# A change to a kernel

A Trainium2 kernel in Tile. Each change is traced through the code before it is run; then its result is given, and at the end why.

## The inputs

The reference program's inputs, by name, type and shape:

~~~text
r_batch_user: int32 [16384, 69]
r_batch_label: int32 [16384, 1]
L0_rec_emb: float32 [100001, 96]
L0_rec_W1: float32 [384, 64]
L0_rec_b1: float32 [64]
L0_rec_a1: float32 [64]
L0_rec_W2: float32 [64, 16]
L0_rec_b2: float32 [16]
L0_rec_W3: float32 [16, 1]
L0_rec_b3: float32 [1]
L0_rec_Wf1: float32 [1056, 200]
L0_rec_bf1: float32 [200]
L0_rec_af1: float32 [200]
L0_rec_Wf2: float32 [200, 80]
L0_rec_bf2: float32 [80]
L0_rec_af2: float32 [80]
L0_rec_Wf3: float32 [80, 1]
L0_rec_bf3: float32 [1]
L0_rec_window: float32 [10, 69]
~~~

## The kernel

This version passes the check below.

~~~python
from contextlib import ExitStack
import numpy as np
import concourse.bass as bass
import concourse.tile as tile
from concourse import mybir
from concourse._compat import with_exitstack
from concourse.masks import make_identity
F32 = mybir.dt.float32
I32 = mybir.dt.int32
AF = mybir.ActivationFunctionType
ALU = mybir.AluOpType
PSUM = bass.MemoryType.PSUM
P = 128
B, F, E, G = 16384, 69, 96, 10
ITEM_NUM = 100000
H1, H2 = 64, 16
D1, D2 = 200, 80
DH = D1 // 2
BLK = 512
NBLK = B // BLK
FM = 64
NTAIL = F - FM
NS = BLK // FM
NMAIN = BLK // NS
NCH = NMAIN + NTAIL
NQ = BLK // P
NT = NCH * 4
NCOL = NT + NQ
NPAIR = NBLK * NCH // 2
S_DICE = float(1.0 / np.sqrt(1.0 + 1e-9))
S_BN = float(1.0 / np.sqrt(1.0 + 1e-5))
POOL_LAG = 8
EARLY = 3 * NMAIN // 4
class Pack:
    def __init__(self, **shapes):
        self.places, self.width = {}, 0
        for name, (row, n, m) in shapes.items():
            self.places[name] = slice(row, row + n), slice(self.width, self.width + m)
            self.width += m
    def of(self, tile, name):
        p, c = self.places[name]
        return tile[p, c]
    def fill(self, **values):
        t = np.zeros((P, self.width), np.float32)
        for name, v in values.items():
            p, c = self.places[name]
            t[p, c] = v
        return t
NEAR = Pack(
    W1=(0, E, 4 * H1),
    b1=(E, 1, H1),
    a1=(0, P, 1),
    W2T=(0, H2, 2 * H1),
    W3=(0, H2, 1),
    b2=(0, H2, 1),
    b3=(0, P, 1),
    wtile=(0, P, 2 * G),
)
FAR = Pack(
    wrow=(0, E, NTAIL * G),
    Wf1=(0, E, (G + 1) * D1),
    Wf2=(0, DH, 2 * D2),
    Wf3=(0, D2, 1),
    bf1=(0, DH, 2),
    af1=(0, DH, 2),
    bf2=(0, D2, 1),
    af2=(0, D2, 1),
    bf3=(0, P, 1),
)
@with_exitstack
def rec_kernel(
    ctx: ExitStack,
    tc: tile.TileContext,
    idx: bass.AP,
    emb: bass.AP,
    rows: bass.AP,
    near: bass.AP,
    far: bass.AP,
    out: bass.AP,
):
    nc = tc.nc
    const = ctx.enter_context(tc.tile_pool(name="const", bufs=1))
    ipool = ctx.enter_context(tc.tile_pool(name="ipool", bufs=2))
    upool = ctx.enter_context(tc.tile_pool(name="upool", bufs=14))
    tpool = ctx.enter_context(tc.tile_pool(name="tpool", bufs=5))
    hpool = ctx.enter_context(tc.tile_pool(name="hpool", bufs=3))
    ypool = ctx.enter_context(tc.tile_pool(name="ypool", bufs=8))
    rpool = ctx.enter_context(tc.tile_pool(name="rpool", bufs=2))
    bpool = ctx.enter_context(tc.tile_pool(name="bpool", bufs=2))
    xpool = ctx.enter_context(tc.tile_pool(name="xpool", bufs=1))
    def by_field(ap):
        return ap.rearrange("e (s o) -> e s o", o=1).to_broadcast([ap.shape[0], NS, FM])
    def load_ids(n):
        t = ipool.tile([P, 2, NCOL], I32, tag="ids", name=f"ids{n}")
        nc.sync.dma_start(out=t.rearrange("p b n -> p (b n)"), in_=idx[n // 2])
        return {n: t[:, 0, :], n + 1: t[:, 1, :]}
    ids = load_ids(0)
    wn = const.tile([P, NEAR.width], F32, name="wn")
    nc.sync.dma_start(out=wn, in_=near)
    wf = const.tile([P, FAR.width], F32, name="wf")
    nc.scalar.dma_start(out=wf, in_=far)
    ident = const.tile([P, P], F32, name="ident")
    make_identity(nc, ident)
    w1 = NEAR.of(wn, "W1").rearrange("e (k h) -> e k h", h=H1)
    Cq = const.tile([E + 1, H1], F32, name="Cq")
    nc.vector.tensor_add(Cq[0:E, :], w1[:, 0, :], w1[:, 2, :])
    nc.vector.tensor_copy(Cq[E : E + 1], NEAR.of(wn, "b1"))
    Wp = w1[:, 3, :]
    As = [const.tile([P, NMAIN // 4, H1], F32, name=f"A{i}") for i in range(2)]
    nc.vector.tensor_sub(As[0][0:E, 0, :], w1[:, 1, :], w1[:, 2, :])
    nc.vector.tensor_copy(As[0][0:E, 1:, :], As[0][0:E, 0:1, :].to_broadcast([E, NMAIN // 4 - 1, H1]))
    nc.vector.tensor_copy(As[1][0:E], As[0][0:E])
    A = As[0][0:E, 0, :]
    uTs = [[const.tile([P, 512], F32, name=f"uT{v}_{i}") for i in range(3)] for v in range(4)]
    def ones():
        for i in range(3):
            for v in range(4):
                nc.vector.tensor_copy(
                    uTs[v][i][E:P, :].rearrange("e (s f) -> e s f", f=FM),
                    by_field(ident[E:P, E + v * NS : E + (v + 1) * NS]),
                )
    qTs = []
    for i in range(2):
        t = const.tile([E + 1, BLK], F32, name=f"qT{i}")
        nc.vector.memset(t[E : E + 1, :], 1.0)
        qTs.append(t)
    a1c = NEAR.of(wn, "a1")
    na1c = const.tile([P, 1], F32, name="na1c")
    nc.vector.tensor_scalar(na1c, a1c, -1.0, 1.0, ALU.mult, ALU.add)
    w3 = NEAR.of(wn, "W3")
    w3b = const.tile([H2, E], F32, name="w3b")
    nc.vector.tensor_copy(w3b, w3.to_broadcast([H2, E]))
    b2m = const.tile([H2, P], F32, name="b2m")
    nc.vector.tensor_copy(b2m, NEAR.of(wn, "b2").to_broadcast([H2, P]))
    v2 = const.tile([P, 32], F32, name="v2")
    nc.vector.memset(v2, 0.0)
    vrep = const.tile([P, E], F32, name="vrep")
    bb = const.tile([P, 1], F32, name="bb")
    R = NEAR.of(wn, "wtile")
    wr = FAR.of(wf, "wrow").rearrange("e (f g) -> e f g", g=G)
    wf1 = FAR.of(wf, "Wf1").rearrange("e (k n) -> e k n", n=D1)
    wf2 = FAR.of(wf, "Wf2").rearrange("e (k n) -> e k n", n=D2)
    wf3 = FAR.of(wf, "Wf3")
    bf1c = [FAR.of(wf, "bf1")[:, i : i + 1] for i in range(2)]
    af1c = [FAR.of(wf, "af1")[:, i : i + 1] for i in range(2)]
    bf2c = FAR.of(wf, "bf2")
    af2c = FAR.of(wf, "af2")
    bf3c = FAR.of(wf, "bf3")
    res = const.tile([P, NBLK * NQ], F32, name="res")
    def dice_weights(b, a, name):
        sb, sa, sna = (const.tile(list(b.shape), F32, name=f"{name}_{k}") for k in range(3))
        nc.vector.tensor_scalar_mul(sb, b, S_BN * S_DICE)
        nc.vector.tensor_scalar_mul(sa, a, S_BN)
        nc.vector.tensor_scalar(sna, a, -S_BN, S_BN, ALU.mult, ALU.add)
        return sb, sa, sna
    dice1 = [dice_weights(b, a, f"dice1_{i}") for i, (b, a) in enumerate(zip(bf1c, af1c))]
    dice2 = dice_weights(bf2c, af2c, "dice2")
    with tc.tile_pool(name="prep_ps", bufs=1, space=PSUM) as pps:
        pv = pps.tile([P, E], F32, name="pv")
        nc.tensor.matmul(pv, NEAR.of(wn, "W2T"), w3b, start=True, stop=True)
        nc.vector.tensor_copy(vrep, pv)
        for i in range(2):
            nc.vector.tensor_copy(v2[i * H1 : (i + 1) * H1, i : i + 1], pv[i * H1 : (i + 1) * H1, 0:1])
        pb = pps.tile([P, 1], F32, name="pb")
        nc.tensor.matmul(pb, b2m, w3, start=True, stop=True)
        nc.vector.tensor_add(bb, pb, NEAR.of(wn, "b3"))
    ps_tr = ctx.enter_context(tc.tile_pool(name="ps_tr", bufs=2, space=PSUM))
    ps_h = ctx.enter_context(tc.tile_pool(name="ps_h", bufs=2, space=PSUM))
    ps_x = ctx.enter_context(tc.tile_pool(name="ps_x", bufs=2, space=PSUM))
    ps_acc = ctx.enter_context(tc.tile_pool(name="ps_acc", bufs=1, space=PSUM))
    ps_m = ctx.enter_context(tc.tile_pool(name="ps_m", bufs=1, space=PSUM))
    V = const.tile([E, NTAIL, D1], F32, name="V")
    def tail_weights(f):
        nc.vector.tensor_scalar_mul(V[:, f, :], wf1[:, 0, :], wr[:, f, 0:1])
        for g in range(1, G):
            nc.vector.scalar_tensor_tensor(
                V[:, f, :], wf1[:, g, :], wr[:, f, g : g + 1], V[:, f, :], ALU.mult, ALU.add
            )
    def gather(table, dst, index):
        nc.gpsimd.indirect_dma_start(
            out=dst,
            out_offset=None,
            in_=table,
            in_offset=bass.IndirectOffsetOnAxis(ap=index, axis=0),
        )
    def chunk(c):
        n, k = divmod(c, NCH)
        if n == NBLK - 1 and k >= EARLY:
            k = NMAIN + k - EARLY if k < EARLY + NTAIL else k - NTAIL
        return n, k
    def head_gather(n):
        q = bpool.tile([P, NQ, E], F32, tag="q", name=f"q{n}")
        for k in range(NQ):
            gather(emb, q[:, k, :], ids[n][:, NT + k : NT + k + 1])
        return q
    def head_turn(n, q):
        pq = ps_x.tile([E, BLK], F32, tag="x", name=f"pq{n}")
        for k in range(NQ):
            nc.tensor.transpose(pq[:, k * P : (k + 1) * P], q[:, k, :], ident)
        nc.vector.tensor_copy(qTs[n % 2][0:E, 0:BLK], pq)
    def head_rows(n):
        for h in range(2):
            pc = ps_x.tile([P, NMAIN // 8, H1], F32, tag="x", name=f"pc{n}_{h}")
            for k in range(NMAIN // 8):
                x = (h * NMAIN // 8 + k) * 4 * NS
                nc.tensor.matmul(pc[E:P, k, :], qTs[n % 2][:, x : x + 4 * NS], Cq, start=True, stop=True)
            nc.scalar.copy(As[n % 2][E:P, h * NMAIN // 8 : (h + 1) * NMAIN // 8, :], pc[E:P])
    turns = [0] * 4
    def room(k):
        v = k % 4 if k < NMAIN else turns.index(min(turns))
        turns[v] += 1
        return uTs[v][turns[v] % len(uTs[v])]
    def fetch(i):
        u = upool.tile([P, 8, E], F32, tag="u", name=f"u{i}")
        uT = []
        quT = tpool.tile([E, 2, 512], F32, tag="quT", name=f"quT{i}")
        for j in range(2):
            n, k = chunk(2 * i + j)
            ptr = ps_tr.tile([E, 512], F32, tag="tr", name=f"ptr{i}_{j}")
            for t in range(4):
                gather(rows, u[:, 4 * j + t, :], ids[n][:, 4 * k + t : 4 * k + t + 1])
                nc.tensor.transpose(ptr[:, t * P : (t + 1) * P], u[:, 4 * j + t, :], ident)
            q = qTs[n % 2][0:E]
            if k < NMAIN:
                nc.vector.tensor_tensor(
                    quT[:, j, :].rearrange("e (s f) -> e s f", f=FM),
                    ptr.rearrange("e (s f) -> e s f", f=FM),
                    by_field(q[:, k * NS : (k + 1) * NS]),
                    ALU.mult,
                )
            else:
                nc.vector.tensor_tensor(quT[:, j, :], ptr, q[:, 0:BLK], ALU.mult)
            uT.append(room(k))
            nc.scalar.copy(uT[j][0:E], ptr)
        return u, uT, quT
    def hidden(i, uT, quT):
        ph = ps_h.tile([P, 512], F32, tag="h", name=f"ph{i}")
        places = [chunk(2 * i + j) for j in range(2)]
        sums = [ph[j * H1 : (j + 1) * H1, :] for j in range(2)]
        for (n, k), p in zip(places, sums):
            if k >= NMAIN:
                nc.tensor.matmul(p, Cq, qTs[n % 2], start=True, stop=False)
        for j, ((n, k), p) in enumerate(zip(places, sums)):
            if k < NMAIN:
                nc.tensor.matmul(p, As[n % 2][:, k // 4, :], uT[j], start=True, stop=False)
            else:
                nc.tensor.matmul(p, A, uT[j][0:E], start=False, stop=False)
        for j, p in enumerate(sums):
            nc.tensor.matmul(p, Wp, quT[:, j, :], start=False, stop=True)
        y = ypool.tile([P, 512], F32, tag="y", name=f"y{i}")
        nc.scalar.activation(y, ph, AF.Sigmoid, scale=S_DICE)
        nc.scalar.activation(y, y, AF.Identity, bias=a1c, scale=na1c)
        nc.vector.tensor_mul(y, ph, y)
        return y
    def attend_rows(b, ys):
        pr = ps_x.tile([P, 512], F32, tag="x", name=f"prow{b}")
        for k, y in enumerate(ys):
            nc.tensor.matmul(pr[32 * k : 32 * (k + 1), :], v2, y, start=True, stop=True)
        row = rpool.tile([P, 512], F32, tag="row", name=f"row{b}")
        nc.scalar.copy(row, pr)
        return row
    def attend_tail(i, j, y, uT):
        n, k = chunk(2 * i + j)
        pa = ps_x.tile([E, 512], F32, tag="x", name=f"pa{i}_{j}")
        nc.tensor.matmul(pa, vrep[j * H1 : (j + 1) * H1, :], y[j * H1 : (j + 1) * H1, :], start=True, stop=True)
        nc.vector.scalar_tensor_tensor(pres[n][:, k - NMAIN, :], pa, bb[0:E], uT[j][0:E], ALU.add, ALU.mult)
    def spread(b, row):
        pt = ps_x.tile([P, 4, 4, 32], F32, tag="x", name=f"patt{b}")
        for t in range(4):
            nc.tensor.transpose(pt[:, t].rearrange("p k j -> p (k j)"), row[:, t * P : (t + 1) * P], ident)
        rw = rpool.tile([P, 16, 2, 2 * G], F32, tag="rw", name=f"rw{b}")
        for j in range(2):
            nc.vector.scalar_tensor_tensor(
                rw[:, :, j, :],
                pt.rearrange("p t k j -> p (t k) j")[:, :, j : j + 1].to_broadcast([P, 16, 2 * G]),
                bb,
                R.rearrange("p (o g) -> p o g", o=1).to_broadcast([P, 16, 2 * G]),
                ALU.add,
                ALU.mult,
            )
        return rw
    def pool(i, u, rw):
        todo = [(j, *chunk(2 * i + j)) for j in range(2)]
        todo = [(j, n, k) for j, n, k in todo if k < NMAIN]
        if not todo:
            return
        pa = ps_acc.tile([E, 2, NS, G], F32, tag="acc", name=f"acc{i}")
        for j, n, k in todo:
            for t in range(4):
                nc.tensor.matmul(
                    pa[:, j, 2 * t : 2 * t + 2, :].rearrange("e n g -> e (n g)"),
                    u[:, 4 * j + t, :],
                    rw[:, 4 * t + i % 4, j, :],
                    start=True,
                    stop=True,
                )
        if len(todo) == 2:
            _, n, k = todo[0]
            nc.vector.tensor_copy(
                pooled[n][:, :, k * NS : (k + 2) * NS].rearrange("e g s -> e s g"),
                pa.rearrange("e j s g -> e (j s) g"),
            )
        else:
            j, n, k = todo[0]
            nc.vector.tensor_copy(
                pooled[n][:, :, k * NS : (k + 1) * NS].rearrange("e g s -> e s g"), pa[:, j]
            )
    def dice(x, g, p, b, weights):
        sb, sa, sna = weights
        nc.scalar.activation(g, p, AF.Sigmoid, bias=sb, scale=S_BN * S_DICE)
        nc.scalar.activation(g, g, AF.Identity, bias=sa, scale=sna)
        nc.vector.scalar_tensor_tensor(x, p, b, g, ALU.add, ALU.mult)
    KTOP = G + 1 + NTAIL
    def top1(n, cols, h, part, p1):
        if part == 0:
            p1 = ps_m.tile([DH, BLK], F32, tag="m", name=f"p1_{n}_{h}_{cols.start}")[:, cols]
        for k in range(part * KTOP // 4, (part + 1) * KTOP // 4):
            if k <= G:
                w, x = wf1[:, k], pooled[n][:, k, cols] if k < G else qTs[n % 2][0:E, cols]
            else:
                w, x = V[:, k - G - 1], pres[n][:, k - G - 1, cols]
            nc.tensor.matmul(p1, w[:, h * DH : (h + 1) * DH], x, start=(k == 0), stop=(k == KTOP - 1))
        if part < 3:
            return p1
        g1 = xpool.tile([DH, BLK], F32, tag="g1", name=f"g1_{n}_{h}_{cols.start}")[:, cols]
        dice(x1s[n][:, h, cols], g1, p1, bf1c[h], dice1[h])
    def top2(n, cols):
        x2 = xpool.tile([D2, BLK], F32, tag="x2", name=f"x2_{n}_{cols.start}")[:, cols]
        g2 = xpool.tile([DH, BLK], F32, tag="g1", name=f"g2_{n}_{cols.start}")[0:D2, cols]
        p2 = ps_m.tile([D2, BLK], F32, tag="m", name=f"p2_{n}_{cols.start}")[:, cols]
        for i in range(2):
            nc.tensor.matmul(p2, wf2[:, i, :], x1s[n][:, i, cols], start=(i == 0), stop=(i == 1))
        dice(x2, g2, p2, bf2c, dice2)
        return x2
    def top3(n, cols, x2):
        k0, k1 = cols.start // P, cols.stop // P
        p3 = ps_m.tile([P, k1 - k0], F32, tag="m", name=f"p3_{n}_{cols.start}")
        for k in range(k1 - k0):
            nc.tensor.matmul(p3[:, k : k + 1], x2[:, k * P : (k + 1) * P], wf3, start=True, stop=True)
        nc.vector.tensor_scalar(res[:, n * NQ + k0 : n * NQ + k1], p3, bf3c, None, ALU.add)
    def store():
        p4 = ps_m.tile([NBLK * NQ, P], F32, tag="m", name="p4")
        nc.tensor.transpose(p4, res, ident)
        r = xpool.tile([NBLK * NQ, P], F32, tag="g1", name="r")
        nc.vector.tensor_copy(r, p4)
        nc.sync.dma_start(out=out.rearrange("(m p) o -> m (p o)", p=P), in_=r)
    pooled, pres, x1s, x2s, qs, us, hs, ys, bands, rws, p1s = ({} for _ in range(11))
    def top_steps(n, cols):
        def half(h, part):
            if n not in x1s:
                x1s[n] = xpool.tile([DH, 2, BLK], F32, tag="x1", name=f"x1_{n}")
            p1s[n] = top1(n, cols, h, part, p1s.get(n))
        steps = [lambda h=h, part=part: half(h, part) for h in range(2) for part in range(4)]
        steps.append(lambda: x2s.__setitem__(n, top2(n, cols)))
        steps.append(lambda: top3(n, cols, x2s.pop(n)))
        return steps
    plan = {}
    def at(step, work):
        plan.setdefault(step, []).append(work)
    for n in range(NBLK):
        first, end = n * NCH // 2, ((n + 1) * NCH - 1) // 2
        if n > 0:
            if n % 2 == 0:
                at(first - 24, lambda n=n: ids.update(load_ids(n)))
            at(first - 14, lambda n=n: qs.__setitem__(n, head_gather(n)))
            at(first - 11, lambda n=n: head_turn(n, qs.pop(n)))
            at(first - 9, lambda n=n: head_rows(n))
        if n < NBLK - 1:
            for s, work in enumerate(top_steps(n, slice(0, BLK))):
                at(end + POOL_LAG + 4 + s, work)
        else:
            for s, work in enumerate(top_steps(n, slice(0, BLK // 2))):
                at(NPAIR - 7 + s, work)
            for s, work in enumerate(top_steps(n, slice(BLK // 2, BLK))):
                at(end + POOL_LAG + 1 + s, work)
    for f in range(NTAIL):
        at(2 + 2 * f, lambda f=f: tail_weights(f))
    with tc.manual_schedule():
        qs[0] = head_gather(0)
        head_turn(0, qs.pop(0))
        head_rows(0)
        ones()
        for i in range(NPAIR + POOL_LAG + 16):
            if 0 <= i - POOL_LAG < NPAIR and i - POOL_LAG in us:
                k = i - POOL_LAG
                pool(k, us.pop(k), rws[k // 4])
            if 0 <= i - 3 < NPAIR and (i - 3) % 4 == 3:
                b = (i - 3) // 4
                bands[b] = attend_rows(b, [ys[4 * b + k] for k in range(4)])
            if 0 <= i - 3 < NPAIR:
                k = i - 3
                uT = hs.pop(k)[0]
                for j in range(2):
                    if chunk(2 * k + j)[1] >= NMAIN:
                        attend_tail(k, j, ys[k], uT)
            if 0 <= i - 4 < NPAIR and (i - 4) % 4 == 3:
                b = (i - 4) // 4
                rws[b] = spread(b, bands.pop(b))
                for k in range(4):
                    ys.pop(4 * b + k)
            if 0 <= i - 2 < NPAIR:
                ys[i - 2] = hidden(i - 2, *hs[i - 2])
            if i == NPAIR - 1:
                for k in range(i - 7, i - 3):
                    pool(k, us.pop(k), rws[k // 4])
            if i < NPAIR:
                for j in range(2):
                    n, k = chunk(2 * i + j)
                    if n not in pooled:
                        pooled[n] = bpool.tile([E, G, BLK], F32, tag="pooled", name=f"pooled{n}")
                        pres[n] = xpool.tile([E, NTAIL, BLK], F32, tag="pre", name=f"pre{n}")
                u, uT, quT = fetch(i)
                us[i], hs[i] = u, (uT, quT)
            for work in plan.pop(i, []):
                work()
        store()
    assert not plan
def kernel(**inputs):
    import concourse.bacc as bacc
    from concourse.bass_utils import run_bass_kernel_spmd
    x = {k.removeprefix("L0_rec_").removeprefix("r_"): np.asarray(v) for k, v in inputs.items()}
    user = x["batch_user"].reshape(NBLK, BLK, F)
    main = user[:, :, :FM].reshape(NBLK, NMAIN * 4, P).transpose(0, 2, 1)
    tail = user[:, :, FM:].reshape(NBLK, NQ, P, NTAIL).transpose(0, 2, 3, 1).reshape(NBLK, P, NTAIL * NQ)
    labels = x["batch_label"].reshape(NBLK, NQ, P).transpose(0, 2, 1)
    window = x["window"]
    wtile = np.zeros((2, FM, 2, G), np.float32)
    for n in range(2):
        wtile[n, :, n, :] = window[:, :FM].T
    ids = np.concatenate([main, tail, labels], axis=2)
    def side_by_side(a, n):
        return a.reshape(n, -1, a.shape[1]).transpose(1, 0, 2).reshape(-1, n * a.shape[1])
    arrays = {
        "idx": ids.reshape(NBLK // 2, 2, P, NCOL).transpose(0, 2, 1, 3).reshape(NBLK // 2, P, 2 * NCOL),
        "emb": x["emb"],
        "rows": np.concatenate([x["emb"][:ITEM_NUM], np.zeros((1, E), np.float32)], axis=0),
        "near": NEAR.fill(
            W1=side_by_side(x["W1"], 4),
            b1=x["b1"],
            a1=np.tile(x["a1"], 2)[:, None],
            W2T=np.tile(x["W2"].T, 2),
            W3=x["W3"],
            b2=x["b2"][:, None],
            b3=x["b3"],
            wtile=wtile.reshape(P, 2 * G),
        ),
        "far": FAR.fill(
            wrow=window[:, FM:].T.reshape(-1),
            Wf1=side_by_side(x["Wf1"], G + 1),
            Wf2=side_by_side(x["Wf2"], 2),
            Wf3=x["Wf3"],
            bf1=x["bf1"].reshape(2, DH).T,
            af1=x["af1"].reshape(2, DH).T,
            bf2=x["bf2"][:, None],
            af2=x["af2"][:, None],
            bf3=x["bf3"],
        ),
    }
    arrays = {f"in_{k}": np.ascontiguousarray(v) for k, v in arrays.items()}
    nc = bacc.Bacc("TRN2", target_bir_lowering=False, num_devices=1)
    args = [
        nc.dram_tensor(k, v.shape, mybir.dt.from_np(v.dtype), kind="ExternalInput").ap() for k, v in arrays.items()
    ]
    out = nc.dram_tensor("out_0", (B, 1), F32, kind="ExternalOutput").ap()
    with tile.TileContext(nc) as tc:
        rec_kernel(tc, *args, out)
    r = run_bass_kernel_spmd(nc, [arrays], core_ids=[0])
    return r.results[0]["out_0"]
~~~

## The check

Each version is built for the chip and then run in the instruction-level simulator with its race detector on. The run must end, and the outputs must be finite and agree with the reference within bounds. A version can fail by a data race, a semaphore race, a deadlock, NaN or inf, wrong values, a read of memory that it has not written, or a refusal by the build. The simulator fills memory that was never written with NaN and refuses most reads of bytes that still belong to an earlier tile. Tile gives a tile its slot at its first write; tiles of one tag take their slots in the order in which the code first writes them, while other ready work may be reordered; a deadlock over slots is found when the kernel is built.

## Change 1, to the kernel above

~~~diff
--- before.py
+++ after.py
@@ -30,7 +30,7 @@
 S_DICE = float(1.0 / np.sqrt(1.0 + 1e-9))
 S_BN = float(1.0 / np.sqrt(1.0 + 1e-5))
 POOL_LAG = 8
-EARLY = 3 * NMAIN // 4
+CLOSE = 8
 class Pack:
     def __init__(self, **shapes):
         self.places, self.width = {}, 0
@@ -82,19 +82,19 @@
     const = ctx.enter_context(tc.tile_pool(name="const", bufs=1))
     ipool = ctx.enter_context(tc.tile_pool(name="ipool", bufs=2))
     upool = ctx.enter_context(tc.tile_pool(name="upool", bufs=14))
-    tpool = ctx.enter_context(tc.tile_pool(name="tpool", bufs=5))
+    tpool = ctx.enter_context(tc.tile_pool(name="tpool", bufs=4))
     hpool = ctx.enter_context(tc.tile_pool(name="hpool", bufs=3))
-    ypool = ctx.enter_context(tc.tile_pool(name="ypool", bufs=8))
+    ypool = ctx.enter_context(tc.tile_pool(name="ypool", bufs=6))
     rpool = ctx.enter_context(tc.tile_pool(name="rpool", bufs=2))
     bpool = ctx.enter_context(tc.tile_pool(name="bpool", bufs=2))
     xpool = ctx.enter_context(tc.tile_pool(name="xpool", bufs=1))
     def by_field(ap):
         return ap.rearrange("e (s o) -> e s o", o=1).to_broadcast([ap.shape[0], NS, FM])
     def load_ids(n):
-        t = ipool.tile([P, 2, NCOL], I32, tag="ids", name=f"ids{n}")
-        nc.sync.dma_start(out=t.rearrange("p b n -> p (b n)"), in_=idx[n // 2])
-        return {n: t[:, 0, :], n + 1: t[:, 1, :]}
-    ids = load_ids(0)
+        t = ipool.tile([P, NCOL], I32, tag="ids", name=f"ids{n}")
+        nc.sync.dma_start(out=t, in_=idx[n])
+        return t
+    ids = {0: load_ids(0)}
     wn = const.tile([P, NEAR.width], F32, name="wn")
     nc.sync.dma_start(out=wn, in_=near)
     wf = const.tile([P, FAR.width], F32, name="wf")
@@ -185,8 +185,8 @@
         )
     def chunk(c):
         n, k = divmod(c, NCH)
-        if n == NBLK - 1 and k >= EARLY:
-            k = NMAIN + k - EARLY if k < EARLY + NTAIL else k - NTAIL
+        if n == NBLK - 1:
+            k = (k - NTAIL) % NCH
         return n, k
     def head_gather(n):
         q = bpool.tile([P, NQ, E], F32, tag="q", name=f"q{n}")
@@ -210,11 +210,13 @@
         v = k % 4 if k < NMAIN else turns.index(min(turns))
         turns[v] += 1
         return uTs[v][turns[v] % len(uTs[v])]
-    def fetch(i):
+    def fetch(i, between=None):
         u = upool.tile([P, 8, E], F32, tag="u", name=f"u{i}")
         uT = []
         quT = tpool.tile([E, 2, 512], F32, tag="quT", name=f"quT{i}")
         for j in range(2):
+            if j == 1 and between:
+                between()
             n, k = chunk(2 * i + j)
             ptr = ps_tr.tile([E, 512], F32, tag="tr", name=f"ptr{i}_{j}")
             for t in range(4):
@@ -252,34 +254,40 @@
         nc.scalar.activation(y, y, AF.Identity, bias=a1c, scale=na1c)
         nc.vector.tensor_mul(y, ph, y)
         return y
-    def attend_rows(b, ys):
-        pr = ps_x.tile([P, 512], F32, tag="x", name=f"prow{b}")
-        for k, y in enumerate(ys):
-            nc.tensor.matmul(pr[32 * k : 32 * (k + 1), :], v2, y, start=True, stop=True)
-        row = rpool.tile([P, 512], F32, tag="row", name=f"row{b}")
+    def attend_rows(b, n):
+        pr = ps_x.tile([P, 512], F32, tag="x", name=f"prow{b}")[0 : 32 * n]
+        for k in range(n):
+            nc.tensor.matmul(pr[32 * k : 32 * (k + 1), :], v2, ys[b + k], start=True, stop=True)
+        row = rpool.tile([P, 512], F32, tag="row", name=f"row{b}")[0 : 32 * n]
         nc.scalar.copy(row, pr)
-        return row
+        bands[b] = row
     def attend_tail(i, j, y, uT):
         n, k = chunk(2 * i + j)
         pa = ps_x.tile([E, 512], F32, tag="x", name=f"pa{i}_{j}")
         nc.tensor.matmul(pa, vrep[j * H1 : (j + 1) * H1, :], y[j * H1 : (j + 1) * H1, :], start=True, stop=True)
         nc.vector.scalar_tensor_tensor(pres[n][:, k - NMAIN, :], pa, bb[0:E], uT[j][0:E], ALU.add, ALU.mult)
-    def spread(b, row):
-        pt = ps_x.tile([P, 4, 4, 32], F32, tag="x", name=f"patt{b}")
+    def spread(b, n):
+        row = bands.pop(b)
+        pt = ps_x.tile([P, 4, n, 32], F32, tag="x", name=f"patt{b}")
         for t in range(4):
-            nc.tensor.transpose(pt[:, t].rearrange("p k j -> p (k j)"), row[:, t * P : (t + 1) * P], ident)
-        rw = rpool.tile([P, 16, 2, 2 * G], F32, tag="rw", name=f"rw{b}")
+            nc.tensor.transpose(
+                pt[:, t].rearrange("p k j -> p (k j)"), row[:, t * P : (t + 1) * P], ident[0 : 32 * n, 0 : 32 * n]
+            )
+        rw = rpool.tile([P, 16, 2, 2 * G], F32, tag="rw", name=f"rw{b}")[:, 0 : 4 * n]
         for j in range(2):
             nc.vector.scalar_tensor_tensor(
                 rw[:, :, j, :],
-                pt.rearrange("p t k j -> p (t k) j")[:, :, j : j + 1].to_broadcast([P, 16, 2 * G]),
+                pt.rearrange("p t k j -> p (t k) j")[:, :, j : j + 1].to_broadcast([P, 4 * n, 2 * G]),
                 bb,
-                R.rearrange("p (o g) -> p o g", o=1).to_broadcast([P, 16, 2 * G]),
+                R.rearrange("p (o g) -> p o g", o=1).to_broadcast([P, 4 * n, 2 * G]),
                 ALU.add,
                 ALU.mult,
             )
-        return rw
-    def pool(i, u, rw):
+        for k in range(n):
+            rws[b + k] = rw[:, k::n]
+            ys.pop(b + k)
+    def pool(i):
+        u, rw = us.pop(i), rws.pop(i)
         todo = [(j, *chunk(2 * i + j)) for j in range(2)]
         todo = [(j, n, k) for j, n, k in todo if k < NMAIN]
         if not todo:
@@ -290,7 +298,7 @@
                 nc.tensor.matmul(
                     pa[:, j, 2 * t : 2 * t + 2, :].rearrange("e n g -> e (n g)"),
                     u[:, 4 * j + t, :],
-                    rw[:, 4 * t + i % 4, j, :],
+                    rw[:, t, j, :],
                     start=True,
                     stop=True,
                 )
@@ -315,10 +323,12 @@
         if part == 0:
             p1 = ps_m.tile([DH, BLK], F32, tag="m", name=f"p1_{n}_{h}_{cols.start}")[:, cols]
         for k in range(part * KTOP // 4, (part + 1) * KTOP // 4):
-            if k <= G:
-                w, x = wf1[:, k], pooled[n][:, k, cols] if k < G else qTs[n % 2][0:E, cols]
+            if k < NTAIL:
+                w, x = V[:, k], pres[n][:, k, cols]
+            elif k == NTAIL:
+                w, x = wf1[:, G], qTs[n % 2][0:E, cols]
             else:
-                w, x = V[:, k - G - 1], pres[n][:, k - G - 1, cols]
+                w, x = wf1[:, k - NTAIL - 1], pooled[n][:, k - NTAIL - 1, cols]
             nc.tensor.matmul(p1, w[:, h * DH : (h + 1) * DH], x, start=(k == 0), stop=(k == KTOP - 1))
         if part < 3:
             return p1
@@ -338,12 +348,18 @@
         for k in range(k1 - k0):
             nc.tensor.matmul(p3[:, k : k + 1], x2[:, k * P : (k + 1) * P], wf3, start=True, stop=True)
         nc.vector.tensor_scalar(res[:, n * NQ + k0 : n * NQ + k1], p3, bf3c, None, ALU.add)
-    def store():
-        p4 = ps_m.tile([NBLK * NQ, P], F32, tag="m", name="p4")
-        nc.tensor.transpose(p4, res, ident)
-        r = xpool.tile([NBLK * NQ, P], F32, tag="g1", name="r")
+    def store(n):
+        p4 = ps_m.tile([n, P], F32, tag="m", name="p4")
+        nc.tensor.transpose(p4, res[:, 0:n], ident)
+        r = xpool.tile([n, P], F32, tag="g1", name="r")
         nc.vector.tensor_copy(r, p4)
-        nc.sync.dma_start(out=out.rearrange("(m p) o -> m (p o)", p=P), in_=r)
+        nc.sync.dma_start(out=out[0 : n * P].rearrange("(m p) o -> m (p o)", p=P), in_=r)
+    def top3_last(x2):
+        p3 = ps_m.tile([1, P], F32, tag="m", name="p3_last")
+        nc.tensor.matmul(p3, wf3, x2, start=True, stop=True)
+        r = xpool.tile([1, P], F32, tag="r1", name="r1")
+        nc.vector.tensor_scalar(r, p3, bf3c[0:1], None, ALU.add)
+        nc.sync.dma_start(out=out[B - P :].rearrange("p o -> o p"), in_=r)
     pooled, pres, x1s, x2s, qs, us, hs, ys, bands, rws, p1s = ({} for _ in range(11))
     def top_steps(n, cols):
         def half(h, part):
@@ -352,68 +368,91 @@
             p1s[n] = top1(n, cols, h, part, p1s.get(n))
         steps = [lambda h=h, part=part: half(h, part) for h in range(2) for part in range(4)]
         steps.append(lambda: x2s.__setitem__(n, top2(n, cols)))
-        steps.append(lambda: top3(n, cols, x2s.pop(n)))
+        if n * BLK + cols.stop < B:
+            steps.append(lambda: top3(n, cols, x2s.pop(n)))
+        else:
+            steps.append(lambda: top3_last(x2s.pop(n)))
         return steps
+    def rows_of(b, n):
+        return lambda: attend_rows(b, n)
+    def spread_of(b, n):
+        return lambda: spread(b, n)
+    def pool_of(k):
+        return lambda: pool(k)
+    def hidden_of(k):
+        return lambda: ys.__setitem__(k, hidden(k, *hs[k]))
+    def tails_of(k):
+        def work():
+            uT = hs.pop(k)[0]
+            for j in range(2):
+                if chunk(2 * k + j)[1] >= NMAIN:
+                    attend_tail(k, j, ys[k], uT)
+        return work
+    def fetch_of(k, between=()):
+        def work():
+            for j in range(2):
+                n = chunk(2 * k + j)[0]
+                if n not in pooled:
+                    pooled[n] = bpool.tile([E, G, BLK], F32, tag="pooled", name=f"pooled{n}")
+                    pres[n] = xpool.tile([E, NTAIL, BLK], F32, tag=f"pre{n == NBLK - 1}", name=f"pre{n}")
+            u, uT, quT = fetch(k, lambda: [w() for w in between])
+            us[k], hs[k] = u, (uT, quT)
+        return work
     plan = {}
-    def at(step, work):
-        plan.setdefault(step, []).append(work)
+    def at(step, *work):
+        plan.setdefault(step, []).extend(work)
+    close = NPAIR - CLOSE
+    for i in range(close):
+        if i >= POOL_LAG:
+            at(i, pool_of(i - POOL_LAG))
+        if i >= 3 and (i - 3) % 4 == 3:
+            at(i, rows_of(i - 6, 4))
+        if i >= 3:
+            at(i, tails_of(i - 3))
+        if i >= 4 and (i - 4) % 4 == 3:
+            at(i, spread_of(i - 7, 4))
+        if i >= 2:
+            at(i, hidden_of(i - 2))
+        at(i, fetch_of(i))
+    c = close
+    at(c, pool_of(c - 8), pool_of(c - 7), tails_of(c - 3), hidden_of(c - 2), fetch_of(c))
+    at(c + 1, pool_of(c - 6), pool_of(c - 5), tails_of(c - 2), hidden_of(c - 1), fetch_of(c + 1))
+    at(c + 2, rows_of(c - 4, 4), tails_of(c - 1), hidden_of(c), spread_of(c - 4, 4), pool_of(c - 4), fetch_of(c + 2))
+    at(c + 3, pool_of(c - 3), pool_of(c - 2), hidden_of(c + 1), fetch_of(c + 3, [hidden_of(c + 2)]))
+    at(c + 4, pool_of(c - 1), fetch_of(c + 4, [hidden_of(c + 3)]))
+    at(c + 5, rows_of(c, 4), spread_of(c, 4), pool_of(c), fetch_of(c + 5, [hidden_of(c + 4)]))
+    at(c + 6, pool_of(c + 1), pool_of(c + 2), fetch_of(c + 6, [hidden_of(c + 5)]))
+    at(c + 7, pool_of(c + 3), rows_of(c + 4, 2), fetch_of(c + 7, [spread_of(c + 4, 2), hidden_of(c + 6)]))
     for n in range(NBLK):
         first, end = n * NCH // 2, ((n + 1) * NCH - 1) // 2
         if n > 0:
-            if n % 2 == 0:
-                at(first - 24, lambda n=n: ids.update(load_ids(n)))
+            at(first - 20, lambda n=n: ids.__setitem__(n, load_ids(n)))
             at(first - 14, lambda n=n: qs.__setitem__(n, head_gather(n)))
             at(first - 11, lambda n=n: head_turn(n, qs.pop(n)))
             at(first - 9, lambda n=n: head_rows(n))
         if n < NBLK - 1:
             for s, work in enumerate(top_steps(n, slice(0, BLK))):
                 at(end + POOL_LAG + 4 + s, work)
-        else:
-            for s, work in enumerate(top_steps(n, slice(0, BLK // 2))):
-                at(NPAIR - 7 + s, work)
-            for s, work in enumerate(top_steps(n, slice(BLK // 2, BLK))):
-                at(end + POOL_LAG + 1 + s, work)
     for f in range(NTAIL):
         at(2 + 2 * f, lambda f=f: tail_weights(f))
+    quarter = [top_steps(NBLK - 1, slice(r * P, (r + 1) * P)) for r in range(NQ)]
+    for s in range(10):
+        at(c - 4 + s // 3, quarter[0][s])
+        at(c + s // 3, quarter[1][s])
+    d = NPAIR
+    at(d, pool_of(c + 4), hidden_of(c + 7), pool_of(c + 5), *quarter[2][0:4], rows_of(c + 6, 2), *quarter[2][4:8])
+    at(d, spread_of(c + 6, 2), quarter[2][8], *quarter[3][0:1])
+    at(d, pool_of(c + 6), pool_of(c + 7))
+    at(d, quarter[2][9], lambda: store(B // P - 1))
+    at(d, *quarter[3][1:])
     with tc.manual_schedule():
         qs[0] = head_gather(0)
         head_turn(0, qs.pop(0))
         head_rows(0)
         ones()
-        for i in range(NPAIR + POOL_LAG + 16):
-            if 0 <= i - POOL_LAG < NPAIR and i - POOL_LAG in us:
-                k = i - POOL_LAG
-                pool(k, us.pop(k), rws[k // 4])
-            if 0 <= i - 3 < NPAIR and (i - 3) % 4 == 3:
-                b = (i - 3) // 4
-                bands[b] = attend_rows(b, [ys[4 * b + k] for k in range(4)])
-            if 0 <= i - 3 < NPAIR:
-                k = i - 3
-                uT = hs.pop(k)[0]
-                for j in range(2):
-                    if chunk(2 * k + j)[1] >= NMAIN:
-                        attend_tail(k, j, ys[k], uT)
-            if 0 <= i - 4 < NPAIR and (i - 4) % 4 == 3:
-                b = (i - 4) // 4
-                rws[b] = spread(b, bands.pop(b))
-                for k in range(4):
-                    ys.pop(4 * b + k)
-            if 0 <= i - 2 < NPAIR:
-                ys[i - 2] = hidden(i - 2, *hs[i - 2])
-            if i == NPAIR - 1:
-                for k in range(i - 7, i - 3):
-                    pool(k, us.pop(k), rws[k // 4])
-            if i < NPAIR:
-                for j in range(2):
-                    n, k = chunk(2 * i + j)
-                    if n not in pooled:
-                        pooled[n] = bpool.tile([E, G, BLK], F32, tag="pooled", name=f"pooled{n}")
-                        pres[n] = xpool.tile([E, NTAIL, BLK], F32, tag="pre", name=f"pre{n}")
-                u, uT, quT = fetch(i)
-                us[i], hs[i] = u, (uT, quT)
+        for i in range(NPAIR + 1):
             for work in plan.pop(i, []):
                 work()
-        store()
     assert not plan
 def kernel(**inputs):
     import concourse.bacc as bacc
@@ -431,7 +470,7 @@
     def side_by_side(a, n):
         return a.reshape(n, -1, a.shape[1]).transpose(1, 0, 2).reshape(-1, n * a.shape[1])
     arrays = {
-        "idx": ids.reshape(NBLK // 2, 2, P, NCOL).transpose(0, 2, 1, 3).reshape(NBLK // 2, P, 2 * NCOL),
+        "idx": ids,
         "emb": x["emb"],
         "rows": np.concatenate([x["emb"][:ITEM_NUM], np.zeros((1, E), np.float32)], axis=0),
         "near": NEAR.fill(
~~~

### Trace

1. Hunks in order.
   - `EARLY` goes and `CLOSE = 8` arrives.
   - `tpool` 5 to 4 and `ypool` 8 to 6.
   - `load_ids` loads one block as `[P, NCOL]`.
   - `chunk` puts the last block's five tail chunks first.
   - `fetch` gains `between`.
   - `attend_rows` and `spread` take group sizes, and they and `pool` keep state in `bands`, `rws`, `ys`, `us` (tags `x`, `row`, `rw`, `acc`).
   - `top1` sums tails first, then the label, then `pooled` (tag `m`).
   - `store(n)` writes the first n rows (tags `m`, `g1`), and `top3_last` writes the last 128 outputs (tags `m`, `r1`).
   - The loop becomes `plan`, with a hand-written close and four quarter tops. `pre` gets two tags.
   - The host passes `ids` unpaired.

2. Constants: NBLK = 32, NMAIN = 64, NTAIL = 5, NCH = 69, NQ = 4, NCOL = 280, NPAIR = 1104, c = 1096, KTOP = 16.

3. `k = (k - NTAIL) % NCH`: raw 0..4 give 64..68 and raw 5..68 give 0..63, so it is a permutation. Block 31 begins at chunk 2139, which is pair 1069, j = 1. Pair 1072 holds k = 0, 1 and pair 1103 holds 62, 63. In `pool`, a pair with two main chunks has consecutive k within one block. For even blocks the pair that crosses carries a tail chunk in j = 0, so it takes the single branch.

4. ids: block n loads at first-20. For n = 1, first = 34 and the step is 14, which is not negative. The gather of its labels is at step 20. With two slots, block n+2's load comes after block n's fetches in code order. Host `ids` has shape [32, 128, 280], and `idx[n]` is [128, 280], matching `t`. Closed.

5. Steady loop. Step 6 runs rows_of(0, 4) with ys 0..3, the last written at step 5. Step 7 runs spread_of(0, 4), and step 8 runs pool(0), which pops `rws[0]`. `rw[:, k::n]` with n = 4 selects 4t+k, the old index. `y` holds at most four or five live tiles against six slots, because rows precede the next `hidden`. `quT` lives from fetch(i) to hidden(i) at i+2, which stands ahead of fetch(i+2): two tiles against four. `u` holds eight or nine against 14. Closed.

6. Does the close keep the dictionaries consistent? The last rows in the loop are at 1094 for 1088..1091, and the spread is at 1095. rows_of(1092, 4) is at 1098, after hidden(1095) at 1097. rows_of(1096, 4) is at 1101, after hidden(1099) at 1100. rows_of(1100, 2) is at 1103, after hidden(1101) at 1102. The last two come at 1104, after hidden(1103). Each pool follows its spread. `between` for 1103 spreads 1100..1101, and their pools are at 1104. No KeyError.

7. `rw` slots: the spread at 1098 needs the tile of 1088 or an older one. Pool(1091) is at 1097, so that tile is free. The spread at 1101 follows pool(1091). The spread at 1103 needs the tile of 1092..1095, whose last pool is at 1100. The spread at 1104 follows pool(1099) at 1103. Closed.

8. Small groups: n = 2 gives `pr[0:64]`, a transpose of [64, 128] with `ident[0:64, 0:64]`, and an output of [128, 64], written as `pt[:, t]` with 2*32 columns. `pt` is [P, 4, 2, 32], 1 KiB in one bank. Shapes agree.

9. Space: growth is 10240 (second `pre`) + 512 (`r1`) - 4096 - 4096 - 2240 = 320 bytes. The total is near the limit, so in bytes per partition: const about 55488, ids 2240, u 43008, quT 16384, y 12288, row and rw 9216, q and pooled 44032, xpool 20480 + 2048 + 4096 + 2048 + 512 = 29184. The sum is 211840 against about 208 KiB. It fits narrowly. PSUM pools are 2+2+2+1+1 = 8 banks.

10. Quarter data: quarter r needs k up to 16r+15. Quarter 0 needs pairs to 1079 and runs from 1092. Quarter 1 needs up to 1087, pooled at 1095, and starts at 1096 after that. Quarter 2 needs up to 1095, pooled at 1100, and runs at 1104. Quarter 3's part 0 covers k = 0..3, all `V` and `pres`, so it may precede the last pools. `store(127)` reads columns 0..126, and quarter 2 writes column 126. Values are sound.

11. Slots of tag `m` at step 1104. `ps_m` has `bufs=1`. The order is:
   - `*quarter[2][0:4]`, `rows_of(c + 6, 2)`, `*quarter[2][4:8]`: p1 of both halves, each opened and finished by `dice`.
   - `quarter[2][8]`: `p2`, finished in `top2`.
   - `*quarter[3][0:1]`: part 0 of half 0 takes a new `p1_31_0_384` and writes it with four matmuls.
   - the two pools.
   - `quarter[2][9], lambda: store(B // P - 1)`: `top3` takes `p3_31_256`, tag `m`, and `store` takes `p4`, tag `m`.
   - `*quarter[3][1:]`: parts 1..3 write the same `p1_31_0_384`, and `dice` reads it.
   
   So `p3` is to be written while `p1_31_0_384` still has twelve matmuls and its readers to come. Its one slot cannot be released before them.

12. Could ready work be reordered to escape, with parts 1..3 going ahead of `p3`? Those matmuls need `pooled`, `V`, `wf1`, `qTs` and `pres`, so that may be possible. Release then still needs `dice` of quarter 3 half 0, whose first act is `nc.scalar.activation(g, p, ...)` into `g1_31_0_384`, tag `g1`, in `xpool` with `bufs=1`. In code order, `r` of `store` (`xpool.tile([n, P], F32, tag="g1", name="r")`) is first written before that `g1`. `nc.vector.tensor_copy(r, p4)` needs `p4`, which needs the slot after `p3`, which needs `p1_31_0_384` released. The cycle is p3 → p1 release → dice's g1 → r → p4 → p3. Reordering across tags does not open it. In plain code order, the first link alone blocks.

13. Is the same shape present earlier? Quarters 0 and 1 run over 1092..1095 and 1096..1099 without interleaving with each other. Block 30's top covers 1081..1090. Each `m` tile there is finished before the next begins, so only step 1104 holds the fault. `top3_last` has its own tag `r1` and follows `p2` in order.

14. Ranking: the slot cycle of steps 11 and 12 holds on every schedule and is met at the build, before any value is computed. The indices, shapes, data order and space trace clean. The forecast is a deadlock over the single `m` slot, tied also through the single `g1` slot.

Verdict before the run: it deadlocks (chance of passing: 4 in 100).

### Result

The version deadlocked.

~~~text
DeadlockException: Deadlock detected!
Tile p3_31_256_72698 (needed by I-72699, InstMatmult from kernel.py::349) is waiting for a slot of tag 'm' of pool 'ps_m' (bufs=1); all of that tag's slots are held by p1_31_0_384_72673.
If the tiles on a line above must be live at the same time, raise bufs= for their tag or give some of them another tag.
  line 504, in kernel: with tile.TileContext(nc) as tc:
~~~

## Why change 1 failed

Another version passed the same check. Against the failing version:

~~~diff
--- before.py
+++ after.py
@@ -349,9 +349,9 @@
             nc.tensor.matmul(p3[:, k : k + 1], x2[:, k * P : (k + 1) * P], wf3, start=True, stop=True)
         nc.vector.tensor_scalar(res[:, n * NQ + k0 : n * NQ + k1], p3, bf3c, None, ALU.add)
     def store(n):
-        p4 = ps_m.tile([n, P], F32, tag="m", name="p4")
+        p4 = ps_x.tile([n, P], F32, tag="x", name="p4")
         nc.tensor.transpose(p4, res[:, 0:n], ident)
-        r = xpool.tile([n, P], F32, tag="g1", name="r")
+        r = xpool.tile([n, P], F32, tag="r", name="r")
         nc.vector.tensor_copy(r, p4)
         nc.sync.dma_start(out=out[0 : n * P].rearrange("(m p) o -> m (p o)", p=P), in_=r)
     def top3_last(x2):
@@ -441,10 +441,8 @@
         at(c + s // 3, quarter[1][s])
     d = NPAIR
     at(d, pool_of(c + 4), hidden_of(c + 7), pool_of(c + 5), *quarter[2][0:4], rows_of(c + 6, 2), *quarter[2][4:8])
-    at(d, spread_of(c + 6, 2), quarter[2][8], *quarter[3][0:1])
-    at(d, pool_of(c + 6), pool_of(c + 7))
-    at(d, quarter[2][9], lambda: store(B // P - 1))
-    at(d, *quarter[3][1:])
+    at(d, quarter[2][8], spread_of(c + 6, 2), quarter[2][9], quarter[3][0])
+    at(d, pool_of(c + 6), pool_of(c + 7), lambda: store(B // P - 1), *quarter[3][1:])
     with tc.manual_schedule():
         qs[0] = head_gather(0)
         head_turn(0, qs.pop(0))
~~~

`ps_m` has `bufs=1`, and `p1`, `p2`, `p3` and `p4` all use tag `m`. At step `d`, `*quarter[3][0:1]` runs part 0 of `top1` for columns 384..511. It takes `p1_31_0_384` and issues four of its 16 matmuls (`KTOP` = 16). Twelve more, and the `dice` that reads the tile, stand in `*quarter[3][1:]`.

Between them comes `quarter[2][9]`, which is `top3` for columns 256..383. Its `p3_31_256` needs the same slot for its first matmul, I-72699. The slot is free only after accesses that the code places behind that matmul, so the build stops, naming exactly these two tiles.

Moving `quarter[2][9]` ahead of `quarter[3][0]` finishes `p3` before the `p1` opens. `store` still falls inside the open `p1`, so moving `p4` to tag `x` of `ps_x` takes it out of the contest for `m`. Tag `r` frees `r` from its place ahead of quarter 3's `g1`. This cures the cycle. The rule, that a tile gets its slot at its first write and tiles of one tag in code order, is in the check's text; the message confirms the holder and the waiter.

On a chip. The build stops while the instructions are being ordered, so no program exists and nothing reaches a chip.

The trace in hindsight. Step 11 decided it: four matmuls issued, twelve left, one slot of `m`. Step 12 adds a link through `g1` and `r`; the message names only tag `m`, so that link is not confirmed by it. The passing version removes it with tag `r`. Step 12's "that may be possible" is settled by a printed line: under `with tc.manual_schedule():` each engine issues its instructions in the written order, so parts 1..3 cannot go ahead of `p3`; its verdict did not need it. Step 9's 211840 bytes recounts correctly, and the 512 bytes of the new tag give 212352, still under about 212,800. The pass of that version also supports steps 3 to 8 and 10, whose indices, groups and quarter data it keeps. One detail of step 3 is false: pair 1069, where block 30 crosses into block 31, holds k = 68 and k = 64, both tail chunks, so `pool` returns early there and does not take the single branch. This is harmless.

To carry over. When an accumulation is split into parts and other work is placed between them, list every other tile of the accumulator's tag first written between its first write and its last reader. With `bufs=1`, under `tc.manual_schedule()`, none may be first written on the same engine ahead of a remaining part, and the helper called in between (`store` here) must be checked for other shared one-slot tags.
